# A change to a kernel

A Trainium2 kernel in raw Bass. Each change is traced through the code before it is run; then its result is given, and at the end why.

## The inputs

The reference program's inputs, by name, type and shape:

~~~text
x: float32 [2, 1024, 256]
ctx_1024: float32 [2, 64, 256]
L0_attn_W_in: float32 [256, 64]
L0_attn_b_in: float32 [64]
L0_attn_W_gate: float32 [256, 256]
L0_attn_b_gate: float32 [256]
L0_attn_W_out: float32 [256, 256]
L0_attn_b_out: float32 [256]
L0_attn_A: float32 [64, 64]
L0_attn_Bm: float32 [64, 64]
L0_attn_C: float32 [256, 64]
L0_attn_D: float32 [256, 64]
L0_xattn_Wq: float32 [256, 256]
L0_xattn_bq: float32 [256]
L0_xattn_Wk: float32 [256, 256]
L0_xattn_bk: float32 [256]
L0_xattn_Wv: float32 [256, 256]
L0_xattn_bv: float32 [256]
L0_xattn_Wo: float32 [256, 256]
L0_xattn_bo: float32 [256]
L0_ffn_Wr: float32 [256, 8]
L0_ffn_br: float32 [8]
L0_ffn_W_up: float32 [4, 256, 682]
L0_ffn_b_up: float32 [4, 682]
L0_ffn_W_down: float32 [8, 682, 256]
L0_ffn_b_down: float32 [8, 256]
~~~

## The kernel

This version passes the check below. Parts that the changes do not touch are left out, as marked.

~~~python
from contextlib import ExitStack
import concourse.bass as bass
from concourse import mybir
def decoder_block(
    nc, x, ctx, w_in, b_in, w_gate, b_gate, w_out, b_out, a_mat, b_mat, c_mat, d_mat,
    wq, bq, wk, bk, wv, bv, wo, bo, wr, br, w_up, b_up, w_down, b_down, out,
):
# ... lines 8 to 13 stand in the diff
    KC = D // P
    TOK = B * T
    L = 8
    CH = T // L
    NT = TOK // P
    NB = 4
    BLK = TOK // NB
    TPB = BLK // P
    NS = w_in.shape[1]
    SE = ctx.shape[1]
    DK = 16
    HD = D // DK
    PR = HD // 2
    E = wr.shape[1]
    TOP = TOK // E
    NG = w_up.shape[0]
    GS = E // NG
    F = w_up.shape[2]
    FC = -(-F // P)
    FP = FC * P
    FR = F - (FC - 1) * P
    assert 3 * FR + 2 == P
    RW = D + E
    EPS = 1e-5
    SCALE = DK ** -0.5
# ... lines 39 to 44 stand in the diff
    UNITS = range(LAG["z1"], NT + LAG["lg"] + 1)
    LEVELS = [1 << k for k in range(7)]
    SOFTMAX_AT = (slice(0, NT - TPB), slice(NT - TPB, NT))
    es = ExitStack()
    with es:
        def dram(name, shape):
            return nc.dram_tensor(name, shape, F32, kind="Internal").ap()
        routed = dram("routed_rows", (TOK, RW))
# ... lines 53 to 59 stand in the diff
            if at is None:
                at = top[0]
                top[0] += size
            assert at + size <= 229344, (name, at + size)
            t = nc.alloc_sbuf_tensor_at(name, shape, dt, offset=at)
            offset_of[name] = at
            end_of[name] = at + size
            return t
        offset_of, end_of = {}, {}
        ident = place("ident", [P, P], F32)
        ones_f = place("ones_f", [P, P], F32)
        ones_r = place("ones_r", [P, P], F32R)
        ones_b = place("ones_b", [P, P], BF16)
# ... lines 73 to 78 stand in the diff
        col_i = place("col_i", [P, P], I32)
        col_f = place("col_f", [P, P], F32)
        colm_i = place("colm_i", [P, P], I32)
        col7_f = place("col7_f", [P, P], F32)
        half_mask = place("half_mask", [P, 2], F32)
        mask_hi3 = place("mask_hi3", [P, 8], F32)
        mask_lo3 = place("mask_lo3", [P, 8], F32)
        mask_16 = place("mask_16", [P, 16], F32)
        steps = place("steps", [P, ROUNDS, 8], F32)
        first = place("first", [P, 2, 4], F32)
        low_count = place("low_count", [P, 3], BF16)
        reset_g = place("reset_g", [P, E, NT], BF16)
        reset_e = place("reset_e", [P, E * B, NT // B], BF16)
        tok_i = place("tok_i", [P, NT], I32)
        junk_m = place("junk_m", [P, 1], F32)
# ... lines 94 to 100 stand in the diff
        edge = place("edge", [P, 4], F32)
        row_f = place("row_f", [P, 1], F32)
        stack_low = place("stack_low", [P, 2], F32)
        stack_sign = place("stack_sign", [P, 2], F32)
        stack_one = place("stack_one", [P, 2], F32)
        b_in_c = place("b_in_c", [P, 1], F32)
        b_gate_c = place("b_gate_c", [P, KC], F32)
        bq_c = place("bq_c", [P, KC], F32)
        bk_c = place("bk_c", [P, KC], F32)
        bv_all = place("bv_all", [P, D], F32)
        br_all = place("br_all", [P, E], F32)
        b_up_c = place("b_up_c", [P, NG, FC], F32)
        wr_s = place("wr_s", [P, KC, 32], F32)
        LGT = place("LGT", [P, P], F32)
        bn6 = place("bn6", [P, 3 * NT, 6], F32)
# ... lines 116 to 189 left out
        idx = place("idx", [P, NT], I32)
# ... lines 191 to 195 left out
        OHH = place("OHH", [P, NT, 16, E], F16, offset_of["MH"])
        OHL = place("OHL", [P, NT, 16, E], F16, end_of["OHH"])
        OHT = place("OHT", [P, NT, 16, E], F16, end_of["OHL"])
        token_b = place("token_b", [P, NT, P], F16, end_of["OHT"])
# ... lines 200 to 208 left out
        row_id = place("row_id", [P, TOK], I32, offset_of["Y"])
# ... lines 210 to 217 left out
        bits = place("bits", [P, 2, P], I32)
# ... lines 219 to 221 left out
        junk = place("junk", [P, 2, P], BF16)
        junk_a = place("junk_a", [P, P], BF16)
        junk_n = place("junk_n", [P, 3], BF16)
        cand = place("cand", [P, ROUNDS + 1, 4], F32)
        follow = place("follow", [P, ROUNDS, 4], F32)
        over = place("over", [P, ROUNDS], F32)
        high_end = place("high_end", [P, 4], F32)
        cnt = place("cnt", [P, ROUNDS, 3], BF16)
        low_end = place("low_end", [P, 4], I32)
        thr_i = place("thr_i", [P, 1], I32)
        junk_f = place("junk_f", [P, 2, 72], F32)
        rt = place("rt", [P, E], F32)
        gt = place("gt", [P, E, NT], BF16)
        ge = place("ge", [P, E, NT], BF16)
# ... lines 236 to 246 stand in the diff
        assert top[0] <= end_of["ML"]
        bank = [es.enter_context(nc.psum_tensor(f"bank{k}", [P, 512], F32)) for k in range(8)]
        step_table = bank[7][:, 256:256 + 8 * ROUNDS].rearrange("p (r j) -> p r j", j=8)
        high_part = bank[7][:, 384:385].bitcast(I32)
        ident_e = bank[7][:, 392:392 + E]
        def sem(name):
            return es.enter_context(nc.semaphore(name))
        filled = [sem(f"filled{k}") for k in range(8)]
        moved = [sem(f"moved{k}") for k in range(8)]
        def live(g, stage):
            return 0 <= g - LAG[stage] < NT
        def batch_of(g, later):
            t = g - LAG["lg"] - later
            return t // TPB if 0 <= t < NT and t % TPB == TPB - 1 else None
# ... lines 261 to 365 left out
        product("pg", 4)
# ... lines 367 to 370 left out
        expert_steps = [("gt", 0)]
        for e in range(E):
# ... lines 373 to 375 left out
            if 0 < e < E - 1:
                expert_steps.append(("gt", e + 1))
            expert_steps.append(("up", e, 1))
            if e == 0:
                expert_steps.append(("gt", 1))
# ... lines 381 to 383 left out
        for step in expert_steps:
            if step[0] == "up":
                product(step, UP_BANKS[(step[1] * FPAIRS + step[2]) % len(UP_BANKS)])
            if step == ("gt", 0):
                product("first_rows", 3)
            if step[0] == "gt":
# ... lines 390 to 395 left out
        def bank_of(name):
            return bank[turn_of[name][0]]
        def wait_filled(eng, name):
            k, u = turn_of[name]
            eng.wait_ge(filled[k], u + 1)
        def wait_moved(eng, name):
            k, u = turn_of[name]
            eng.wait_ge(moved[k], u + 1)
# ... lines 404 to 409 left out
        def sem_filled(name):
            return filled[turn_of[name][0]]
        def sem_moved(name):
            return moved[turn_of[name][0]]
# ... lines 414 to 431 left out
            sem(n) for n in ("kf_made", "kh_made", "kl_made", "ks_in", "sel_made", "vb_made", "vb_init")]
        KS_IN = 16 * 3 * (PR // KC)
        ln_stats, ln_var, ln_pool, ln_scale = sem("ln_stats"), sem("ln_var"), sem("ln_pool"), sem("ln_scale")
        ln3_shift, ln1_out, ln2_out = sem("ln3_shift"), sem("ln1_out"), sem("ln2_out")
        ln2_out_dve = sem("ln2_out_dve")
        ln3_out, ln3_out_dve = sem("ln3_out"), sem("ln3_out_dve")
        step_made = sem("step_made")
        q_hi, qs_in = sem("q_hi"), [sem("qs_in0"), sem("qs_in1")]
        bo_added = sem("bo_added")
        rec_made = sem("rec_made")
        low_digit, sel_in, qm_made, qm_in = \
            sem("low_digit"), sem("sel_in"), sem("qm_made"), [sem("qm_in0"), sem("qm_in1")]
        nm_hi, nm_made = sem("nm_hi"), sem("nm_made")
        ath_made = sem("ath_made")
        lm_made, ex_made, s2_made, routed_made = [
# ... lines 447 to 454 stand in the diff
        wu_in, wd_in = [sem("wu_in0"), sem("wu_in1")], [sem("wd_in0"), sem("wd_in1")]
        wd_masked, wu_zero, stack_masks = sem("wd_masked"), sem("wu_zero"), sem("stack_masks")
        wu_hi, wu_lo_pool, wu_lo_dve = sem("wu_hi"), sem("wu_lo_pool"), sem("wu_lo_dve")
        wd_hi, wd_lo, wd_lo_dve = sem("wd_hi"), sem("wd_lo"), sem("wd_lo_dve")
        fth_made = sem("fth_made")
        mid_made, mh_made = sem("mid_made"), sem("mh_made")
        y_in = [sem(f"y_in{q}") for q in range(NT // 2)]
        y_out = sem("y_out")
        rows_ready, rows_made = sem("rows_ready"), sem("rows_made")
        outh_made = sem("outh_made")
        dve_step, act_step, pool_step = sem("dve_step"), sem("act_step"), sem("pool_step")
        def chain(eng, s):
            count = [0]
            def link(ins):
                count[0] += 1
                ins.then_inc(s, 1)
                eng.wait_ge(s, count[0])
# ... lines 472 to 476 left out
        def _(sp):
# ... lines 478 to 486 left out
            with nc.allow_non_contiguous_dma(reason="short bias columns"):
                sp.dma_start(b_gate_c[:], b_gate.rearrange("(c p) -> p c", p=P)).then_inc(bias1_in, 16)
                sp.dma_start(b_out_all[:], b_out.rearrange("(a n) -> a n", a=1).to_broadcast([P, D]))\
# ... lines 490 to 495 left out
                sp.dma_start(bv_all[:], bv.rearrange("(a n) -> a n", a=1).to_broadcast([P, D])).then_inc(kv_in, 16)
# ... lines 497 to 499 left out
            with nc.allow_non_contiguous_dma(reason="short bias columns"):
                sp.dma_start(bo_all[:], bo.rearrange("(a n) -> a n", a=1).to_broadcast([P, D]))\
                    .then_inc(bias2_in, 16)
                sp.dma_start(br_all[:], br.rearrange("(a n) -> a n", a=1).to_broadcast([P, E]))\
# ... lines 504 to 522 left out
            for n in range(NB):
# ... lines 524 to 539 left out
                sp.dma_start(QS[KQ:P, r, 2:PR, :].bitcast(F32),
                             NMT[0:32, r:r + 1, :].to_broadcast([32, PR - 2, BLK]).bitcast(F32))\
# ... lines 542 to 552 left out
            def load_down(e):
# ... lines 554 to 563 left out
                sp.dma_start(WDR[3 * FR:P, e % 2, FC - 1, :], b_down[e:e + 1, :].to_broadcast([2, D]))\
# ... lines 565 to 597 left out
        def _(pool):
# ... lines 599 to 601 left out
            pool.memset(ones_b[:], 1.0).then_inc(ones_made, 1)
            link(pool.memset(ident[:], 0.0))
            pool.affine_select(out=ident[:], in_=ident[:], compare_op=ALU.not_equal, fill=1.0,
# ... lines 605 to 607 left out
            pool.tensor_copy(mx_s[NS:P, NS:P], ident[NS:P, NS:P]).then_inc(mx_made, 1)
# ... lines 609 to 623 left out
            link(pool.memset(reset_g[:], 1.0))
            link(pool.memset(reset_g[:, :, 0:1], 0.0))
            link(pool.memset(reset_e[:], 1.0))
            link(pool.memset(reset_e[:, :, 0:1], 0.0))
# ... lines 628 to 647 left out
            link(pool.tensor_tensor(stack_low[:, 0:1], edge[:, 0:1], edge[:, 1:2], ALU.subtract))
            link(pool.tensor_tensor(stack_low[:, 1:2], edge[:, 1:2], edge[:, 2:3], ALU.subtract))
            link(pool.tensor_tensor(stack_low[:, 1:2], stack_low[:, 1:2], edge[:, 3:4], ALU.add))
            link(pool.tensor_scalar(stack_sign[:], stack_low[:], -2.0, 1.0, ALU.mult, ALU.add))
            pool.tensor_tensor(stack_sign[:, 0:1], stack_sign[:, 0:1], edge[:, 2:3], ALU.subtract)\
# ... lines 653 to 655 left out
            for n in range(NB):
                wait_filled(pool, ("xt", n, KC - 1))
                xs = X[:, TPB * n:TPB * (n + 1), 0:D]
                pool.tensor_tensor(xs, xs, b_out_all[:].unsqueeze(1).to_broadcast([P, TPB, D]), ALU.add)\
                    .then_inc(xb_added, 1)
            pool.wait_ge(head_masks, 1)
            for c in range(KC):
                wait_moved(pool, ("kt", c))
                for b in range(B):
                    pool.tensor_tensor(
                        KM[:, b, c], kt_s[:, c, b * SE:(b + 1) * SE].unsqueeze(1).to_broadcast([P, HD // KC, SE]),
                        mask_hi3[:].unsqueeze(2).to_broadcast([P, HD // KC, SE]), ALU.mult).then_inc(km_made, 1)
# ... lines 668 to 670 left out
            pool.tensor_tensor(kl_s[:], kf_s[:], kh_s[:].bitcast(F32), ALU.subtract).then_inc(kl_made, 1)
            pool.wait_ge(kl_made, 1)
            def scale(k, width=1, shifted=True):
                at = slice(k, k + width)
                pool.wait_ge(ln_var, k + width)
                link(pool.tensor_scalar(var_eps[:, at].unsqueeze(2), mean_var[:, at, 1:2], EPS, None, ALU.add))
# ... lines 677 to 679 left out
                if shifted:
                    pool.tensor_scalar(shift[:, k:k + 1], mean_var[:, k, 0:1], rstd[:, k:k + 1], -1.0,
                                       ALU.mult, ALU.mult).then_inc(ln_scale, 1)
            for g in UNITS:
# ... lines 684 to 686 left out
                if n is not None:
# ... lines 688 to 691 left out
                    pool.tensor_tensor(xs, xs, bo_all[:].unsqueeze(1).to_broadcast([P, TPB, D]), ALU.add)\
                        .then_inc(bo_added, 1)
                if live(g, "z2"):
# ... lines 695 to 697 left out
                    if t < BY_POOL:
                        pool.tensor_scalar(X[:, t, 0:D], X[:, t, 0:D], mean_var[:, k, 0:1], rstd[:, k:k + 1],
                                           ALU.subtract, ALU.mult).then_inc(ln2_out, 1)
            phase2_over(pool)
            pool.memset(WUR[:, :, :, F + 2 * FR:FP], 0.0).then_inc(wu_zero, 1)
            def up_low(g):
                pool.wait_ge(wu_hi, g + 1)
                pool.tensor_tensor(WUL[:, g % 2], WUR[:, g % 2], WUH[:, g % 2].bitcast(F32), ALU.subtract)\
                    .then_inc(wu_lo_pool, 1)
            def down_low(e):
# ... lines 708 to 711 left out
                pool.tensor_scalar(last, last, stack_low[:, 1:2], None, ALU.mult).then_inc(wd_masked, 1)
                pool.tensor_tensor(WDL[:, e % 3, 0:FC - 1], WDR[:, e % 2, 0:FC - 1],
                                   WDH[:, e % 3, 0:FC - 1].bitcast(F32), ALU.subtract)
                pool.wait_ge(wd_masked, e + 1)
                pool.tensor_tensor(WDL[:, e % 3, FC - 1], last, WDH[:, e % 3, FC - 1].bitcast(F32), ALU.add)\
# ... lines 717 to 730 left out
            for e in range(E - 1):
                if e:
                    pool.wait_ge(scattered[e - 1], 32)
                for h in range(2):
                    wait_moved(pool, ("dn", e, h))
                    pool.indirect_dma_start(
                        summed, bass.IndirectOffsetOnAxis(ap=idx[:, 2 * e + h:2 * e + h + 1].bitcast(U32), axis=0),
                        OUT[:, (2 * e + h) % 4, :], None, compute_op=ALU.add).then_inc(scattered[e], 16)
# ... lines 739 to 741 left out
        def _(act):
# ... lines 743 to 759 left out
            for n in range(NB):
# ... lines 761 to 769 left out
                act.activation(TW[:, n + 1, :], bank[5][0:NS, 0:NS], ACT.Copy).then_inc(moved[5], 1)
# ... lines 771 to 778 left out
            for i in range(L):
                if POWER_AT.get(i, 256) < 256:
                    m = POWER_AT[i]
                    wait_filled(act, ("tw", m))
                    act.activation(TW[:, 4 + i, :], bank[5][0:NS, 0:NS], ACT.Copy).then_inc(moved[5], 1)
                if i == 0:
                    act.wait_ge(bias1_in, 16 * 3)
                if i == 1:
                    wait_filled(act, "cd")
                    act.activation(cdt_s[:], bank[0][:, 0:D], ACT.Copy).then_inc(moved[0], 1)
                    wait_filled(act, "ctx")
                    for c in range(KC):
                        got = bank[1][:, c * P:(c + 1) * P].rearrange("p (b s) -> p b s", b=B)
                        last = act.activation(ctd_s[:, c], got.unsqueeze(2).to_broadcast([P, B, 2, SE]), ACT.Copy)
                    last.then_inc(moved[1], 1)
                if i == 4:
                    wait_filled(act, "w1")
                    act.activation(W1[:], bank[3][:, 0:D], ACT.Copy).then_inc(moved[3], 1)
# ... lines 797 to 801 left out
            for k in range(len(LEVELS)):
# ... lines 803 to 805 left out
                if k in KT_AT:
                    c = KT_AT[k]
                    wait_filled(act, ("kt", c))
                    act.activation(kt_s[:, c], bank[c][:, 0:B * SE], ACT.Identity, bias=bk_c[:, c:c + 1])\
                        .then_inc(moved[c], 1)
# ... lines 811 to 842 left out
            for g in UNITS:
                n = block_of(g, "x1t")
                if n is not None:
                    for c in range(KC):
# ... lines 847 to 850 left out
                        act.activation(X1[n][:, c], bank[c][:], ACT.Copy).then_inc(moved[c], 1)
# ... lines 852 to 855 left out
                for half in range(2):
# ... lines 857 to 859 left out
                    if half == 0 and block_of(g, "nmt") is not None:
# ... lines 861 to 870 left out
                        act.activation(QS[KQ:P, n % 2, 0, :], bank[0][0:32, :], ACT.Copy).then_inc(qm_made, 1)
                        act.activation(NMT[0:32, n % 2, :], bank[0][0:32, :], ACT.Copy).then_inc(moved[0], 1)
# ... lines 873 to 933 left out
            def tokens_spread(part):
                at = slice(part * NT // 2, (part + 1) * NT // 2)
                act.activation(token_b[:, at], token_f[:, at].unsqueeze(2).to_broadcast([P, NT // 2, P]), ACT.Copy)\
# ... lines 937 to 973 left out
            for step in expert_steps:
                e = step[1]
                if step[0] == "gt":
# ... lines 977 to 992 left out
            for h in range(2):
                wait_filled(act, ("dn", E - 1, h))
                act.activation(OUTH[:, h], bank[3 + h][:, 0:D], ACT.Copy, scale=XG[:, NT - 2 + h, D + E - 1:D + E])\
# ... lines 996 to 999 left out
        def _(pe):
            order = [0] * 8
            def turn(name):
# ... lines 1003 to 1005 left out
                if u:
                    pe.wait_ge(moved[k], u)
                return bank[k]
# ... lines 1009 to 1017 left out
            def keep_busy(b, n):
                for _ in range(n):
                    pe.matmul(bank[b][:, :], ones_b[:], ones_b[:].unsqueeze(1).to_broadcast([P, 4, P]),
                              start=True, stop=True)
            ALLP = slice(None)
            def power(m):
# ... lines 1024 to 1032 left out
                pe.matmul(o[0:NS, 0:width * NS], TW[:, l, :], rhs, start=True, stop=True).then_inc(filled[4], 1)
                if m < 256:
                    o = turn(("tw", m))
                    pe.matmul(o[0:NS, 0:NS], own, TW[:, l, :], start=True, stop=True).then_inc(filled[5], 1)
            def x_transposed(n):
                pe.wait_ge(x_in[n], 16)
                for c in range(KC):
                    o = turn(("xt", n, c))
                    for s in range(TPB):
                        last = pe.transpose(o[:, s * P:(s + 1) * P], X[:, TPB * n + s, c * P:(c + 1) * P], ident[:])
# ... lines 1043 to 1047 left out
            for n in range(NB):
                if n + 1 < NB:
                    x_transposed(n + 1)
                if n == 0:
                    pe.wait_ge(ab_in, 48)
                    o = turn("ab")
                    pe.transpose(o[0:NS, 0:P], ab_s[:, :], ident[:]).then_inc(filled[3], 1)
# ... lines 1055 to 1063 left out
            def scan_constants():
                pe.wait_ge(cd_in, 32)
                o = turn("cd")
                for c in range(KC):
                    last = pe.transpose(o[:, c * P:(c + 1) * P], cd_s[:, c, :], ident[:])
                last.then_inc(filled[0], 1)
                pe.wait_ge(kv_in, 80)
                o = turn("ctx")
                for c in range(KC):
                    last = pe.transpose(o[:, c * P:(c + 1) * P], ctx_s[:, c * P:(c + 1) * P], ident[:])
                last.then_inc(filled[1], 1)
            def output_weight():
# ... lines 1076 to 1078 left out
                pe.matmul(o[:, 0:D], mx_s[:], cdt_s[:], start=True, stop=True).then_inc(filled[3], 1)
# ... lines 1080 to 1109 left out
            for k, d in enumerate(LEVELS):
# ... lines 1111 to 1121 left out
                if k in KT_AT:
# ... lines 1123 to 1128 left out
                    last.then_inc(filled[m], 1)
                if k in V_AT:
# ... lines 1131 to 1135 left out
                    last.then_inc(filled[4 + b], 1)
# ... lines 1137 to 1169 left out
            def transposed(n):
                pe.wait_ge(ln1_out, TPB * (n + 1))
                for c in range(KC):
                    o = turn(("x1t", n, c))
                    for s in range(TPB):
                        last = pe.transpose(o[:, s * P:(s + 1) * P], X[:, TPB * n + s, c * P:(c + 1) * P], ident[:])
                    last.then_inc(filled[c], 1)
# ... lines 1177 to 1193 left out
            def maxima_transposed(n):
                pe.wait_ge(nm_made, TPB * (n + 1))
                o = turn(("nmt", n))
                for s in range(TPB):
                    last = pe.transpose(o[0:32, s * P:(s + 1) * P],
                                        NMS[:, n % 2, s].rearrange("p j l h -> p (j l h)").bitcast(F32), ident[:])
                last.then_inc(filled[0], 1)
# ... lines 1201 to 1226 left out
            def attention_transposed(t):
                wait_moved(pe, ("pv", t))
                o = turn(("att", t))
                for c in range(KC):
                    last = pe.transpose(o[:, c * P:(c + 1) * P], ATT[:, t % TPB, c * P:(c + 1) * P], ident[:])
# ... lines 1232 to 1238 left out
            def x2_transposed(t):
                pe.wait_ge(*((ln2_out, t + 1) if t < BY_POOL else (ln2_out_dve, t - BY_POOL + 1)))
                o = turn(("x2t", t))
                for c in range(KC):
                    last = pe.transpose(o[:, c * P:(c + 1) * P], X[:, t, c * P:(c + 1) * P], ident[:])
# ... lines 1244 to 1256 left out
            def logits_transposed(n):
                o = turn(("lgt", n))
                wait_moved(pe, ("lg", n))
                pe.transpose(o[:, 0:P], LGT[:], ident[:]).then_inc(sem_filled(("lgt", n)), 1)
# ... lines 1261 to 1297 left out
                if g - LAG["x2t"] == NT - 1:
                    logits(NB - 1, range(TPB - 1))
                if live(g, "x2t"):
                    x2_transposed(g - LAG["x2t"])
            pe.wait_ge(s2_made, 2)
            o = turn("st")
            pe.transpose(o[:, 0:P], S2[:].rearrange("p t e -> p (t e)"), ident[:]).then_inc(filled[0], 1)
            pe.wait_ge(masks_made, 1)
            for r in range(ROUNDS):
                o = turn(("tot", r))
                pe.matmul(o[:, 0:3], same_expert[:], low_count[:], start=True, stop=False)
                pe.wait_ge(cnt_act, r + 1)
                pe.wait_ge(cnt_made, r + 1)
                pe.matmul(o[:, 0:3], same_expert[:], cnt[:, r, :], start=False, stop=True)\
                    .then_inc(sem_filled(("tot", r)), 1)
# ... lines 1313 to 1332 stand in the diff
                    pe.wait_ge(onehot_made, 2 * t // NT + 1)
                last = pe.matmul(o[:, 0:P], OHH[:, t].rearrange("p s e -> p (s e)"),
                                 OHT[:, t].rearrange("p s e -> p (s e)"), start=(t == 0), stop=(t == NT - 1))
            last.then_inc(filled[6], 1)
            pe.wait_ge(lh_made, 1)
            o = turn("idx")
            pe.matmul(o[:, 0:16], lh[:].rearrange("p a l -> p (a l)"), mask_16[:], start=True, stop=True)\
                .then_inc(filled[7], 1)
            def tokens(e):
                if e == 0:
                    o = turn("first_rows")
                    pe.wait_ge(first_rows_in, 16)
                    for c in range(KC):
                        last = pe.transpose(o[:, c * P:(c + 1) * P], XG[:, 0, c * P:(c + 1) * P], ident[:])
                    last.then_inc(sem_filled("first_rows"), 1)
                o = turn(("gt", e))
                pe.wait_ge(gathered[e], 16 if e == 0 else 32)
                for c in range(KC):
                    for h in range(1 if e == 0 else 0, 2):
                        last = pe.transpose(o[:, (2 * c + h) * P:(2 * c + h + 1) * P],
                                            XG[:, 2 * e + h, c * P:(c + 1) * P], ident[:])
                last.then_inc(sem_filled(("gt", e)), 1)
            def up(e, p):
                g = e // GS
                if p == 0:
# ... lines 1358 to 1362 left out
                    else:
                        wait_moved(pe, ("gt", e))
                o = turn(("up", e, p))
                for i in range(2):
                    f = 2 * p + i
                    cols = slice(f * P, (f + 1) * P)
                    if (e, p, i) == (0, 0, 0):
                        for n, (w, x) in enumerate(((WUH, FTH), (WUL, FTH), (WUH, FTL))):
                            if x is FTL:
                                wait_moved(pe, "first_rows")
                                wait_moved(pe, ("gt", e))
# ... lines 1374 to 1381 left out
            def down(e):
                pe.wait_ge(wd_hi, e + 1)
                wait_down_low(pe, e)
                for h, p in ((0, 0), (1, 0), (0, 1), (0, 2), (1, 1), (1, 2)):
# ... lines 1386 to 1389 left out
                    for f in range(2 * p, 2 * p + 2):
# ... lines 1391 to 1394 left out
                        else:
                            pe.matmul(o[:, 0:D], ML[:, e % 4, f, cols], WDL[:, e % 3, f], start=False, stop=True)\
                                .then_inc(filled[3 + h], 1)
# ... lines 1398 to 1400 left out
            for kind, *at in expert_steps:
                {"gt": tokens, "up": up, "dn": down}[kind](*at)
# ... lines 1403 to 1406 left out
            for q in range(NT // 2):
                o = turn(("sum", q))
                for i in range(2):
# ... lines 1410 to 1415 left out
                    if q >= BY_PE:
                        if i == 0:
                            pe.wait_ge(y_in[q], 16)
                        last = pe.matmul(o[:, at], ident[:], Y[:, 2 * q + i, :], start=False, stop=True)
                last.then_inc(sem_filled(("sum", q)), 1)
        @block.vector
        def _(dve):
            link = chain(dve, dve_step)
            def low(w, src, n):
                dve.wait_ge(w_hi, n)
                dve.tensor_tensor(w[1][:], src[:], w[0][:].bitcast(F32), ALU.subtract).then_inc(w_lo, 1)
            low(WIN, win_s, 1)
            def x_low(n):
                for c in range(KC):
                    dve.wait_ge(xh_made, KC * n + c + 1)
                    dve.tensor_tensor(XL[:, n, c], bank_of(("xt", n, c))[:], XH[:, n, c].bitcast(F32), ALU.subtract)\
                        .then_inc(sem_moved(("xt", n, c)), 1)
            def head_rows():
                dve.wait_ge(pool_consts, 1)
                dve.tensor_scalar(pbits[:, 0:1], pidx[:], 4, 1, ALU.logical_shift_right, ALU.bitwise_and)
                dve.tensor_scalar(pbits[:, 1:2], pidx[:], 4, None, ALU.logical_shift_right)
# ... lines 1437 to 1444 left out
            dve.tensor_copy(mx_s[0:NS, :], bank[3][0:NS, 0:P]).then_inc(moved[3], 1)
            wait_moved(dve, "ab")
            dve.tensor_copy(TW[:, 0, :], mx_s[0:NS, 0:NS]).then_inc(tw1_made, 1)
            for n in range(NB):
# ... lines 1449 to 1453 left out
                wait_filled(dve, ("pw", m))
                width = m if m < L else 1
                to = PW[:, m + 1:2 * m + 1, :] if m < L else PB[:, 0:1, :]
                dve.tensor_copy(to, bank[4][0:NS, 0:width * NS].rearrange("p (k n) -> p k n", n=NS))\
                    .then_inc(moved[4], 1)
            low(WG, wg_s, 2)
            def masks(part):
                if part == 0:
                    for k, (sh, m) in ((2, (0, 7)), (4, (3, 7)), (5, (6, 1))):
                        dve.tensor_scalar(pbits[:, k:k + 1], pidx[:], sh, m, ALU.logical_shift_right,
                                          ALU.bitwise_and)
                    dve.tensor_scalar(colm_i[:], col_i[:], 7, None, ALU.bitwise_and)
                    dve.tensor_scalar(col8_i[:], col_i[:], 3, None, ALU.logical_shift_right)
                    link(dve.tensor_copy(pf[:, 6:7], pidx[:]))
                if part == 1:
# ... lines 1469 to 1474 stand in the diff
                                          ALU.add)
                    dve.tensor_scalar(pf[:, 1:2], pf[:, 2:3], 2.0, pf[:, 5:6], ALU.mult, ALU.add)
                    link(dve.tensor_copy(col7_f[:], colm_i[:]))
                if part == 2:
                    link(dve.tensor_copy(step_f[:], tok_i[:]))
                    for b in range(B):
                        at = slice(b * NT // B, (b + 1) * NT // B)
                        dve.tensor_scalar(token_f[:, at], step_f[:, at], chunk_start[:, b:b + 1], None, ALU.add)
                if part == 4:
                    dve.tensor_copy(digit_b[:], col8_i[:].rearrange("p (s e) -> p s e", e=E))
                    dve.tensor_scalar(mask_own[:], col_f[:, 0:E], pf[:, 2:3], None, ALU.is_equal)
                    dve.tensor_scalar(same_expert[:], col7_f[:], pf[:, 2:3], None, ALU.is_equal)
                    dve.tensor_scalar(before_b[:], col_f[:], pf[:, 6:7], None, ALU.is_gt)
                if part == 5:
                    dve.tensor_scalar(mask_lo3[:], col_f[:, 0:8], pf[:, 4:5], None, ALU.is_equal)
                    dve.tensor_scalar(mask_16[:], col_f[:, 0:16], pf[:, 1:2], None, ALU.is_equal)
                if part >= 6:
                    a, b, sh = ((1, 2, 2), (2, 4, 4), (4, 8, 8), (8, ROUNDS, 16))[part - 6]
                    link(dve.tensor_scalar(steps[:, a:b, :], steps[:, 0:b - a, :], 2.0 ** -sh, None, ALU.mult))
                if part == 9:
                    dve.tensor_scalar(junk_m[:], col_f[:, 0:1], 0.0, None, ALU.mult).then_inc(masks_made, 1)
# ... lines 1496 to 1499 left out
            for i in range(L):
# ... lines 1501 to 1505 left out
                if i in POWER_AT:
                    wait_filled(dve, ("pw", POWER_AT[i]))
                    dve.tensor_copy(PB[:, i, :], bank[4][0:NS, 0:NS]).then_inc(moved[4], 1)
                between_steps(i)
            for k, d in enumerate(LEVELS):
# ... lines 1511 to 1516 left out
                dve.tensor_tensor(HS[:, :, 1 + d:CH + 1], HS[:, :, 1 + d:CH + 1],
                                  bank_of(name)[0:NS, 0:B * (CH - d)].rearrange("p (b c) -> p b c", b=B), ALU.add)\
                    .then_inc(sem_moved(name), 1)
                if k in V_AT:
# ... lines 1521 to 1524 left out
                    got, bias = [w.rearrange("p (j h d) -> p j h d", j=PR, h=2) for w in (bank[4 + b][:, 0:D], bv_all[:])]
                    dve.tensor_tensor(VB[0:SE, b, :, 0, 0:DK], got[0:SE, :, 0, :], bias[0:SE, :, 0, :], ALU.add)\
                        .then_inc(vb_made, 1)
                    dve.tensor_tensor(VB[SE:P, b, :, 1, 0:DK], got[SE:P, :, 1, :], bias[SE:P, :, 1, :], ALU.add)\
                        .then_inc(moved[4 + b], 1)
            wait_moved(dve, ("carry", len(LEVELS) - 1))
            dve.tensor_copy(hu4[:, :, 0, :], HS[:, :, 0:CH]).then_inc(h_start, 1)
            for q in range(4):
# ... lines 1533 to 1537 left out
                dve.tensor_tensor(to, to, got, ALU.add).then_inc(sem_moved(name), 1)
            def gated(n):
                for c in range(KC):
                    wait_filled(dve, ("y", n, c))
                    wait_moved(dve, ("gate", 2 * n + c))
                    dve.tensor_tensor(G[:, n, c], bank_of(("y", n, c))[:], G[:, n, c], ALU.mult)\
# ... lines 1544 to 1546 left out
            def add(which, t, name):
# ... lines 1548 to 1551 left out
                dve.tensor_tensor(r, bank_of(name)[:, 0:D], r, ALU.add).then_inc(sem_moved(name), 1)
# ... lines 1553 to 1576 left out
            def maxima_low(t):
                dve.wait_ge(nm_hi, t + 1)
                ns = NMS[:, t // TPB % 2, t % TPB]
                dve.tensor_tensor(ns[:, :, 1, :], by_pair(t), ns[:, :, 0, :].bitcast(F32), ALU.subtract)\
                    .then_inc(nm_made, 1)
            def biased(n):
# ... lines 1583 to 1586 left out
                dve.tensor_tensor(lgt[:, TPB * n:TPB * n + TPB, :], got,
                                  br_all[:].unsqueeze(1).to_broadcast([P, TPB, E]), ALU.add)\
                    .then_inc(sem_moved(("lgt", n)), 1)
            LATE = NT - 3
            def second_normalise(t):
                k = norm_at[2, t]
                dve.wait_ge(ln_pool, k + 1)
                dve.tensor_scalar(X[:, t, 0:D], X[:, t, 0:D], mean_var[:, k, 0:1], rstd[:, k:k + 1],
                                  ALU.subtract, ALU.mult).then_inc(ln2_out_dve, 1)
            def largest(part):
# ... lines 1597 to 1599 left out
                dve.tensor_tensor(lm[:, at], lgt[:, at], mxl[:, at].unsqueeze(2).to_broadcast([P, at.stop - at.start, E]),
                                  ALU.subtract).then_inc(lm_made, 1)
            def probabilities(part):
                at = SOFTMAX_AT[part]
                dve.wait_ge(ex_made, part + 1)
                link(dve.tensor_reduce(sm[:, at], ex[:, at], AX.X, ALU.add))
                link(dve.reciprocal(rcp[:, at], sm[:, at]))
                dve.tensor_tensor(S2[:, at], ex[:, at], rcp[:, at].unsqueeze(2).to_broadcast([P, at.stop - at.start, E]),
                                  ALU.mult).then_inc(s2_made, 1)
            def weighted_sums(t):
                return bank_of(("pv", t))[:, 0:34 * PR].rearrange("p (h d) -> p h d", d=DK + 1)
            def inverse_sums(t):
                wait_filled(dve, ("pv", t))
                dve.reciprocal(REC[:, t % 2, :].unsqueeze(2), weighted_sums(t)[:, :, DK:DK + 1]).then_inc(rec_made, 1)
            def attended(t):
# ... lines 1615 to 1617 left out
                dve.tensor_tensor(ATT[:, t % TPB, :].rearrange("p (h d) -> p h d", d=DK), weighted_sums(t)[:, :, 0:DK],
                                  REC[:, t % 2, :].unsqueeze(2).to_broadcast([P, HD, DK]), ALU.mult)\
                    .then_inc(sem_moved(("pv", t)), 1)
            for g in UNITS:
                z1, mx, pv, z2 = [g - LAG[k] for k in ("z1", "mx", "pv", "z2")]
                if live(g, "z1"):
                    add(1, z1, ("z1", z1))
# ... lines 1625 to 1648 left out
                for c in range(KC):
                    n = block_of(g - c, "q")
                    if n is not None:
                        dve.wait_ge(q_hi, KC * n + c + 1)
                        dve.scalar_tensor_tensor(QL[:, n % 2, c], bank_of(("q", n, c))[:], bq_c[:, c:c + 1],
                                                 QH[:, n % 2, c].bitcast(F32), ALU.add, ALU.subtract)\
# ... lines 1655 to 1657 left out
                if live(g, "att"):
                    t = g - LAG["att"]
                    dve.wait_ge(ath_made, t + 1)
                    dve.tensor_tensor(ATL[:, t % 2].rearrange("p c k -> p (c k)"), bank_of(("att", t))[:, 0:D],
                                      ATH[:, t % 2].rearrange("p c k -> p (c k)").bitcast(F32), ALU.subtract)\
                        .then_inc(sem_moved(("att", t)), 1)
                if live(g, "z2"):
                    add(2, z2, ("z2", z2))
# ... lines 1666 to 1684 left out
            dve.tensor_copy(ident_e, ident[:, 0:E])
# ... lines 1686 to 1688 left out
            found = bank[0][:, 0:P].bitcast(I32)
            link(dve.tensor_scalar(bits[:, 0], found, 16, 16, ALU.logical_shift_right, ALU.logical_shift_left))
            dve.tensor_copy(HV[:], bits[:, 0]).then_inc(cand_made, 1)
            for r in range(ROUNDS):
                dve.wait_ge(cand_made, r + 1)
                values = HV if r < HIGH_ROUNDS else XV
                for j in range(2):
                    last = dve.tensor_scalar(junk[:, j, :], values[:], cand[:, r, j:j + 1], 0.0, ALU.is_ge,
                                             ALU.add, accum_out=cnt[:, r, j:j + 1])
                last.then_inc(cnt_made, 1)
                link(dve.tensor_tensor(follow[:, r], cand[:, r, :], step_table[:, r, 4:8], ALU.add))
                if r == 0:
                    dve.tensor_scalar(bits[:, 1], found, 0xFFFF, None, ALU.bitwise_and).then_inc(moved[0], 1)
# ... lines 1702 to 1706 left out
                if r > 1:
                    dve.tensor_copy(junk_f[:], bank[7][:, 256:328].unsqueeze(1).to_broadcast([P, 2, 72]))
                name = ("tot", r)
                wait_filled(dve, name)
                dve.tensor_scalar(junk_n[:], bank_of(name)[:, 0:3], TOP - 0.5, 0.0, ALU.is_ge, ALU.add,
# ... lines 1712 to 1715 left out
                last = dve.scalar_tensor_tensor(reached, step_table[:, r, 0:4], over[:, r:r + 1], follow[:, r],
                                                ALU.mult, ALU.add)
                if r + 1 == HIGH_ROUNDS:
                    link(last)
                    dve.wait_ge(rest_made, 1)
                    last = dve.scalar_tensor_tensor(XV[:], HV[:], high_end[:, 3:4], LV[:], ALU.subtract, ALU.add)
                last.then_inc(cand_made, 1)
            dve.wait_ge(cand_made, ROUNDS + 1)
            link(dve.tensor_tensor(thr_i[:], high_part, low_end[:, 3:4], ALU.bitwise_or))
            dve.tensor_scalar(rt[:], ident_e, thr_i[:].bitcast(F32), None, ALU.mult)\
                .then_inc(rt_made, 1)
            probs = S2[:].rearrange("p t e -> p e t")
            limit = bank[3][:, 0:E].unsqueeze(2).to_broadcast([P, E, NT])
            flat = lambda t: t[:].rearrange("p e t -> p (e t)")
            wait_filled(dve, "thr")
# ... lines 1731 to 1757 stand in the diff
                one_hot(OHL, 1, b).then_inc(low_digit, 1)
                one_hot(OHH, 0, b)
                dve.wait_ge(low_digit, b + 1)
                dve.wait_ge(step_made, b + 1)
                dve.tensor_tensor(flat3(OHT, b), flat3(OHL, b),
                                  token_b[:, b * h:(b + 1) * h].rearrange("p t s -> p (t s)"), ALU.mult)\
                    .then_inc(onehot_made, 1)
            wait_filled(dve, "ids")
            dve.tensor_tensor(ym[:], bank[6][:, 0:P].rearrange("p (s e) -> p s e", e=E),
                              mask_own[:].unsqueeze(1).to_broadcast([P, 16, E]), ALU.mult).then_inc(moved[6], 1)
            wait_moved(dve, "ids")
            link(dve.tensor_reduce(lk[:], ym[:], AX.X, ALU.add))
            dve.tensor_tensor(lh[:], lk[:].unsqueeze(1).to_broadcast([P, 8, 16]),
                              mask_lo3[:].unsqueeze(2).to_broadcast([P, 8, 16]), ALU.mult).then_inc(lh_made, 1)
            wait_filled(dve, "idx")
            dve.tensor_copy(idx[:], bank[7][:, 0:16]).then_inc(moved[7], 1)
            dve.wait_ge(stack_masks, 1)
            def experts_out(e):
                for h in range(2):
# ... lines 1777 to 1780 left out
                    dve.tensor_scalar(OUT[:, s % 4, :], bank[3 + h][:, 0:D], XG[:, s, D + e:D + e + 1], None,
                                      ALU.mult).then_inc(moved[3 + h], 1)
            def middle_low(e, p):
# ... lines 1784 to 1786 left out
                if p < FPAIRS - 1:
                    fs = slice(2 * p, 2 * p + 2)
                    dve.tensor_tensor(ML[:, e % 4, fs], mid, MH[:, e % 4, fs].bitcast(F32), ALU.subtract)\
                        .then_inc(sem_moved(("up", e, p)), 1)
                else:
                    dve.tensor_tensor(ML[:, e % 4, FC - 2], mid[:, 0], MH[:, e % 4, FC - 2].bitcast(F32), ALU.subtract)
                    dve.scalar_tensor_tensor(ML[:, e % 4, FC - 1], mid[:, 1], stack_low[:, 0:1],
                                             MH[:, e % 4, FC - 1].bitcast(F32), ALU.mult, ALU.add)\
                        .then_inc(sem_moved(("up", e, p)), 1)
            def down_low(e):
                dve.wait_ge(wd_hi, e + 1)
                dve.tensor_tensor(WDL[:, e % 3, 0:FC - 1], WDR[:, e % 2, 0:FC - 1],
                                  WDH[:, e % 3, 0:FC - 1].bitcast(F32), ALU.subtract)
                dve.scalar_tensor_tensor(WDL[:, e % 3, FC - 1], WDR[:, e % 2, FC - 1], stack_low[:, 1:2],
                                         WDH[:, e % 3, FC - 1].bitcast(F32), ALU.mult, ALU.add)\
                    .then_inc(wd_lo_dve, 1)
            for step in expert_steps:
                e = step[1]
                if step[0] == "gt":
                    got = bank_of(step)[:, :].rearrange("p (c n) -> p c n", c=KC)
                    if e == 0:
                        dve.wait_ge(fth_made, 1)
                        dve.tensor_tensor(FTL[:, 0, :, 0:P], bank_of("first_rows")[:, 0:TOP].rearrange("p (c n) -> p c n", c=KC),
                                          FTH[:, 0, :, 0:P].bitcast(F32), ALU.subtract).then_inc(sem_moved("first_rows"), 1)
                    dve.wait_ge(fth_made, e + 2)
                    at = slice(P if e == 0 else 0, TOP)
                    dve.tensor_tensor(FTL[:, e % 4, :, at], got[:, :, at], FTH[:, e % 4, :, at].bitcast(F32),
                                      ALU.subtract).then_inc(sem_moved(step), 1)
                if step[0] == "up":
# ... lines 1816 to 1818 left out
                    if step[2] == 2 and e % GS == 0 and e // GS + 1 < NG:
                        g = e // GS + 1
                        dve.wait_ge(wu_hi, g + 1)
                        dve.tensor_tensor(WUL[:, g % 2], WUR[:, g % 2], WUH[:, g % 2].bitcast(F32),
                                          ALU.subtract).then_inc(wu_lo_dve, 1)
# ... lines 1824 to 1831 left out
            for h in range(2):
                dve.wait_ge(outh_made, h + 1)
                dve.scalar_tensor_tensor(OUTL[:, h], bank[3 + h][:, 0:D], XG[:, NT - 2 + h, D + E - 1:D + E],
                                         OUTH[:, h].bitcast(F32), ALU.mult, ALU.subtract).then_inc(moved[3 + h], 1)
            def last_sum(q):
                if q < BY_PE:
# ... lines 1838 to 1840 left out
                    dve.tensor_tensor(r, bank_of(("sum", q))[:], r, ALU.add).then_inc(sem_moved(("sum", q)), 1)
# ... lines 1842 to 1855 left out
            def last_shift(group):
# ... lines 1857 to 1859 left out
                dve.scalar_tensor_tensor(shift[:, at].unsqueeze(2), mean_var[:, at, 0:1], -1.0,
                                         rstd[:, at].unsqueeze(2), ALU.mult, ALU.mult).then_inc(ln3_shift, 1)
            def last_normalise(group):
                t0, count = LAST_GROUPS[group]
                dve.wait_ge(ln_pool, 2 * NT + group + 1)
                for t in range(t0, t0 + count):
                    k = 2 * NT + t
                    dve.tensor_scalar(Y[:, t, :], added(t), mean_var[:, k, 0:1], rstd[:, k:k + 1],
                                      ALU.subtract, ALU.mult).then_inc(ln3_out_dve, 1)
# ... lines 1869 to 1896 left out
~~~

## The check

Each version is built for the chip and then run in the instruction-level simulator with its race detector on. The run must end, and the outputs must be finite and agree with the reference within bounds. A version can fail by a data race, a semaphore race, a deadlock, NaN or inf, wrong values, a read of memory that it has not written, or a refusal by the build. The simulator fills memory that was never written with NaN and refuses most reads of bytes that still belong to an earlier tile.

## Change 1, to the kernel above

~~~diff
--- before.py
+++ after.py
@@ -8,6 +8,7 @@
     F32, F32R, BF16 = mybir.dt.float32, mybir.dt.float32r, mybir.dt.bfloat16
     F16 = mybir.dt.float16
     I32, U32 = mybir.dt.int32, mybir.dt.uint32
+    I16 = mybir.dt.int16
     ALU, ACT, AX = mybir.AluOpType, mybir.ActivationFunctionType, mybir.AxisListType
     B, T, D = x.shape
     P = 128
@@ -39,6 +40,7 @@
     ROUNDS = 15
     HIGH_ROUNDS = 7
     KQ = 3 * 32
+    FAR = 4096
     LAG = {"z1": -5, "mx": 2, "nmt": 6, "sc": 7, "pv": 11, "att": 12, "z2": 13, "x2t": 15, "lg": 16}
     LOW_BY_DVE = 2
     BY_POOL = 8
@@ -53,7 +55,7 @@
         summed = dram("summed_rows", (TOK, D))
         top = [16512]
         def place(name, shape, dt, at=None):
-            size = 2 if dt in (BF16, F16) else 4
+            size = 2 if dt in (BF16, F16, I16) else 4
             for s in shape[1:]:
                 size *= s
             size = -(-size // 32) * 32
@@ -73,6 +75,7 @@
         ident_b = place("ident_b", [P, P], BF16)
         same_expert = place("same_expert", [P, P], BF16)
         before_b = place("before_b", [P, P], BF16)
+        taken_b = place("taken_b", [P, P], BF16)
         pidx = place("pidx", [P, 1], I32)
         pbits = place("pbits", [P, 8], I32)
         pf = place("pf", [P, 8], F32)
@@ -94,7 +97,7 @@
         step_f = place("step_f", [P, NT], F32)
         chunk_start = place("chunk_start", [P, B], F32)
         col8_i = place("col8_i", [P, P], I32)
-        digit_b = place("digit_b", [P, 16, E], F16)
+        digit_b = place("digit_b", [P, 16, E], I16)
         token_f = place("token_f", [P, NT], F32)
         warm = place("warm", [P, 1], F32)
         mask_own = place("mask_own", [P, E], F32)
@@ -236,11 +239,9 @@
         eq = place("eq", [P, E, NT], BF16)
         cig = place("cig", [P, E, NT], BF16)
         cie = place("cie", [P, E * B, NT // B], BF16)
-        cxg = place("cxg", [P, E, NT], BF16)
-        cxe = place("cxe", [P, E, NT], BF16)
-        sl = [place(f"sl{k}", [P, E, NT], F32) for k in range(5)]
-        sl_i = place("sl_i", [P, 3, E, NT], I32)
-        sl_f = place("sl_f", [P, 2, NT, E], F16)
+        slot_g = place("slot_g", [P, E, NT], F32)
+        slot = place("slot", [P, NT, E], I16)
+        digits = place("digits", [P, 2, NT, E], I16)
         ym = place("ym", [P, 16, E], F32)
         lk = place("lk", [P, 16], F32)
         lh = place("lh", [P, 8, 16], F32)
@@ -447,8 +448,8 @@
             sem(n) for n in ("lm_made", "ex_made", "s2_made", "routed_made")]
         routed_out, summed_out = sem("routed_out"), sem("summed_out")
         cand_made, cnt_act, rest_made = sem("cand_made"), sem("cnt_act"), sem("rest_made")
-        cnt_made, rt_made, prefix_in, slots_made, onehot_made, lh_made = [
-            sem(n) for n in ("cnt_made", "rt_made", "prefix_in", "slots_made", "onehot_made", "lh_made")]
+        cnt_made, rt_made, above_in, equal_in, onehot_made, lh_made = [
+            sem(n) for n in ("cnt_made", "rt_made", "above_in", "equal_in", "onehot_made", "lh_made")]
         gathered = [sem(f"gathered{e}") for e in range(E)]
         first_rows_in = sem("first_rows_in")
         scattered = [sem(f"scattered{e}") for e in range(E)]
@@ -1313,20 +1314,23 @@
             pe.wait_ge(rt_made, 1)
             o = turn("thr")
             pe.matmul(o[:, 0:E], ones_f[:], rt[:], start=True, stop=True).then_inc(filled[3], 1)
-            pe.wait_ge(prefix_in, 1)
+            pe.wait_ge(above_in, 1)
             rows_g = cig[:, :, NT - 1:NT].to_broadcast([P, E, NT])
             rows_e = cie[:, :, NT // B - 1:NT // B].to_broadcast([P, E * B, NT // B])
             flat = lambda t: t[:].rearrange("p e t -> p (e t)")
             o = turn("pg")
             pe.matmul(o[:, 0:P], before_b[:], rows_g, start=True, stop=False)
-            pe.matmul(o[:, 0:P], ident_b[:], flat(cxg), start=False, stop=True).then_inc(filled[4], 1)
+            pe.matmul(o[:, 0:P], taken_b[:], flat(gt), start=False, stop=False)
+            pe.matmul(o[:, 0:P], ident_b[:], flat(cig), start=False, stop=True).then_inc(filled[4], 1)
             o = turn("pe")
-            pe.matmul(o[:, 0:P], before_b[:], rows_e, start=True, stop=False)
-            pe.matmul(o[:, 0:P], ident_b[:], flat(cxe), start=False, stop=False)
+            pe.matmul(o[:, 0:P], ones_b[:], rows_g, start=True, stop=False)
+            pe.matmul(o[:, 0:P], taken_b[:], flat(eq), start=False, stop=False)
+            pe.wait_ge(equal_in, 1)
+            pe.matmul(o[:, 0:P], before_b[:], rows_e, start=False, stop=False)
             second = o[:, 0:P].rearrange("p (e b j) -> p e b j", e=E, b=B)[:, :, 1, :]
             first_rows = cie[:].rearrange("p (e b) j -> p e b j", b=B)[:, :, 0, NT // B - 1:NT // B]
             pe.matmul(second, ones_b[:], first_rows.to_broadcast([P, E, NT // B]), start=False, stop=False)
-            pe.matmul(o[:, 0:P], ones_b[:], rows_g, start=False, stop=True).then_inc(filled[5], 1)
+            pe.matmul(o[:, 0:P], ident_b[:], flat(cie), start=False, stop=True).then_inc(filled[5], 1)
             o = turn("ids")
             for t in range(NT):
                 if t % (NT // 2) == 0:
@@ -1469,6 +1473,7 @@
                     dve.tensor_copy(pf[:, 2:3], pbits[:, 2:3])
                     dve.tensor_copy(pf[:, 4:6], pbits[:, 4:6])
                     link(dve.tensor_copy(ident_b[:], ident[:]))
+                    dve.tensor_scalar(taken_b[:], ident[:], -float(FAR), None, ALU.mult)
                 if part == 3:
                     for b in range(B):
                         dve.tensor_scalar(chunk_start[:, b:b + 1], pf[:, 6:7], float(L), float(b * T), ALU.mult,
@@ -1731,27 +1736,22 @@
             dve.tensor_tensor(gt[:], probs, limit, ALU.is_gt)
             dve.tensor_tensor(ge[:], probs, limit, ALU.is_ge).then_inc(moved[3], 1)
             wait_moved(dve, "thr")
-            dve.tensor_tensor(eq[:], ge[:], gt[:], ALU.subtract)
-            link(dve.tensor_tensor_scan(flat(cig), flat(reset_g), flat(gt), 0.0, ALU.mult, ALU.add))
-            link(dve.tensor_tensor_scan(flat(cie), flat(reset_e), flat(eq), 0.0, ALU.mult, ALU.add))
-            link(dve.tensor_tensor(cxg[:], cig[:], gt[:], ALU.subtract))
-            dve.tensor_tensor(flat(cxe), flat(cie), flat(eq), ALU.subtract).then_inc(prefix_in, 1)
-            dve.tensor_scalar(sl[2][:], ge[:], -4096.0, 4096.0, ALU.mult, ALU.add)
+            link(dve.tensor_tensor(eq[:], ge[:], gt[:], ALU.subtract))
+            dve.tensor_tensor_scan(flat(cig), flat(reset_g), flat(gt), 0.0, ALU.mult, ALU.add).then_inc(above_in, 1)
+            dve.tensor_tensor_scan(flat(cie), flat(reset_e), flat(eq), 0.0, ALU.mult, ALU.add).then_inc(equal_in, 1)
             wait_filled(dve, "pg")
-            dve.tensor_tensor(flat(sl[0]), bank[4][:, 0:P], flat(gt), ALU.mult).then_inc(moved[4], 1)
+            dve.tensor_scalar(flat(slot_g), bank[4][:, 0:P], FAR - 1.0, None, ALU.add).then_inc(moved[4], 1)
             wait_filled(dve, "pe")
-            dve.tensor_tensor(flat(sl[1]), bank[5][:, 0:P], flat(eq), ALU.mult).then_inc(moved[5], 1)
+            wait_moved(dve, "pg")
+            dve.scalar_tensor_tensor(slot[:].rearrange("p t e -> p e t"), bank[5][:, 0:P].rearrange("p (e t) -> p e t", e=E),
+                                     FAR - 1.0, slot_g[:], ALU.add, ALU.min).then_inc(moved[5], 1)
             wait_moved(dve, "pe")
-            link(dve.tensor_tensor(sl[3][:], sl[0][:], sl[1][:], ALU.add))
-            link(dve.tensor_tensor(sl_i[:, 0], sl[3][:], sl[2][:], ALU.add))
-            dve.tensor_scalar(sl_i[:, 1], sl_i[:, 0], 4, None, ALU.logical_shift_right)
-            link(dve.tensor_scalar(sl_i[:, 2], sl_i[:, 0], 15, None, ALU.bitwise_and))
-            dve.tensor_copy(sl_f[:], sl_i[:, 1:3].rearrange("p k e t -> p k t e")).then_inc(slots_made, 1)
-            dve.wait_ge(slots_made, 1)
+            link(dve.tensor_scalar(digits[:, 1], slot[:], 15, None, ALU.bitwise_and))
+            dve.tensor_scalar(digits[:, 0], slot[:], 4, None, ALU.logical_shift_right)
             h = NT // 2
             def one_hot(out, k, b):
                 at = slice(b * h, (b + 1) * h)
-                return dve.tensor_tensor(out[:, at], sl_f[:, k, at, :].unsqueeze(2).to_broadcast([P, h, 16, E]),
+                return dve.tensor_tensor(out[:, at], digits[:, k, at, :].unsqueeze(2).to_broadcast([P, h, 16, E]),
                                          digit_b[:].unsqueeze(1).to_broadcast([P, h, 16, E]), ALU.is_equal)
             flat3 = lambda t, b: t[:, b * h:(b + 1) * h].rearrange("p t s e -> p (t s e)")
             for b in range(B):
~~~

### Trace

1. The hunks in order.
 - `I16` is added, `FAR = 4096` is added, and `place` sizes I16 at 2 bytes.
 - `taken_b` [P,P] BF16 is new; `digit_b` goes from F16 to I16.
 - `cxg`, `cxe`, `sl`, `sl_i` and `sl_f` go; `slot_g` F32, `slot` I16 and `digits` I16 come.
 - Semaphores `prefix_in` and `slots_made` become `above_in` and `equal_in`.
 - PE: the "pg" group (bank 4) and the "pe" group (bank 5) get new terms and a second wait.
 - DVE masks: `taken_b = ident * -4096`.
 - DVE slots: two scans, one add, one fused add/min, two digit operations, then `one_hot` on `digits`.

2. Space. `taken_b` adds 256 bytes per partition early on. With P=128 and E*NT=128, `cxg`, `cxe`, `sl`, `sl_i` and `sl_f` release 512+2560+1536+512 = 5120 bytes, and `slot_g`, `slot` and `digits` take 512+256+512 = 1280. `digit_b` keeps its 256. The late tail shrinks; the regions in between move by 256, and their total cannot be formed from the printed lines.

3. Is `taken_b` ready for PE? It is written in masks after `link(dve.tensor_copy(ident_b[:], ident[:]))`. PE waits `masks_made` (part 9) and then `above_in`, both signalled by later DVE instructions. The Trainium skill's TensorE page states DVE is strict FIFO, and a signalled, much later instruction follows this write, with many waits on completed DVE work between. -4096 is exact in BF16. `ident` is already an input of the instruction just before. Closed.

4. Is the arithmetic right for a token above the threshold? "pg" is before + (-4096) + cig, with cig inclusive. Adding 4095 gives before + cig - 1, the old exclusive prefix. With the first such token, 0 + 1 - 4096 + 4095 = 0. For a token not above, slot_g is at least 4095.

5. For an equal token, "pe" is total_g - 4096 + before_e + (batch 0 total if b=1) + cie, then +4095: total_g + exclusive rank. A non-equal token gives at least 4095. The `min` picks the valid one, since `gt` and `eq` are disjoint. A neither-token stays at 4095 or more, whose high digit is at least 255 and matches none of 0..15. An equal token past the 256th slot has high digit 16 or more and is also dropped. The largest values are a few thousand above 4095 at most, inside int16. Values agree with the old ones.

6. Accumulation flags. "pg" has start on its first matmul over columns 0:128, then two without start. "pe" starts with `ones_b`/`rows_g` over all 128 columns; the partial `second` write follows without start; `flat(cie)` ends it. The bits are set everywhere before `second`, so it adds. Closed.

7. Are the PE reads of `gt`, `eq`, `cig` and `cie` ordered? `gt` completes before `wait_moved(dve, "thr")` passes. `eq` is under `link`, so it is complete before the scans are issued. `cig` is signalled by `above_in`. `cie` is read only after `pe.wait_ge(equal_in, 1)`: `rows_e`, `first_rows` and `flat(cie)` all stand below that wait. Closed.

8. Could this deadlock? DVE issues both scans before `wait_filled(dve, "pg")`; PE needs 1 and 1. Each semaphore has one increment and one waiter. Bank 4 is released by the `slot_g` write, bank 5 by the `slot` write. No cycle.

9. Operands. `scalar_tensor_tensor` reads one PSUM tensor (bank 5) and one SBUF tensor (`slot_g`), so the one-PSUM-input rule holds. All outputs are in SBUF. Bitwise and shift run int16 to int16; `is_equal` takes two int16 inputs to F16. `digit_b` is 0..15 from `col8_i`. Closed as far as the printed rules go.

10. Same-engine reads in the slot part. `slot_g` is written with `moved[4]`; `wait_moved(dve, "pg")` stands before its read. `slot` carries `moved[5]`; `wait_moved(dve, "pe")` stands before both digit operations. `digits[:, 1]` is under `link`, so it is complete before the next instruction.

11. What covers `digits[:, 0]`? It is issued after that link: `dve.tensor_scalar(digits[:, 0], slot[:], 4, None, ALU.logical_shift_right)`, with no increment. The removed code signalled `slots_made` on its last conversion and waited for it. Trip b=0: `one_hot(OHL, 1, 0).then_inc(low_digit, 1)` reads `digits[:, 1]`; `one_hot(OHH, 0, 0)` reads `digits[:, 0, 0:8]`. The first wait after the write is `dve.wait_ge(low_digit, b + 1)`, which comes after the OHH instruction. Trip b=1 comes after that wait and is covered.

12. Does the OHL instruction between them order the pair? The Trainium skill's VectorE page says DRAIN is not a visibility fence and that a same-engine read-after-write needs care; it reports that one intervening op removed the staleness as measured. That is an observation about silicon, not a semaphore edge. The neighbouring `link` on `eq`, also separated from its DVE reader by one scan, shows the code itself putting a wait on such a pair. For a detector that asks for a semaphore between the write and the read, the b=0 pair on `digits[:, 0]` has none.

13. Weighing. Values, flags, PE waits and dtypes hold. The one open access is OHH at b=0 reading `digits[:, 0]` without any wait on its writer, present on every schedule. The forecast is a data race; the remaining chance of a pass rests on the intervening instruction being accepted as ordering.

Verdict before the run: it fails with a data race (chance of passing: 24 in 100).

### Result

The version failed with a data race.

~~~text
RaceCondition: Single-core race (core 0)
READ(digits_213) without proper synchronization with prior op WRITE(digits_213) which is DVE instruction #436, but this READ is only synchronized with DVE instructions through #435.
Prior Instruction I-4511 : DVE TensorScalarPtr wait:S[dve_step]>=36 out=[dt.int16@digits_213_set:[[256, 128], [1, 128]]] in=[dt.int16@slot_212_set:[[128, 128], [1, 128]], 4] op0=AluOpType.logical_shift_right reverse0=False op1=AluOpType.bypass reverse1=False apply_transpose=False is_tensor_scalar_addr=False is_scalar_tensor_tensor=False is_tensor_tensor_scan=False negate_second_output=False 
Current Instruction I-4513 : DVE TensorTensor out=[dt.float16@OHH_172_set:[[2048, 128], [1, 1024]]] in=[dt.int16@digits_213_set:[[256, 128], [8, 8], [0, 16], [1, 8]], dt.int16@digit_b_78_set:[[128, 128], [0, 8], [1, 128]]] op=AluOpType.is_equal 
~~~

## Trying a fix

Steps 11 and 12 found this fault. The write I-4511, DVE instruction #436, is the shift into `digits[:, 0]`; the read I-4513 is `one_hot(OHH, 0, 0)`, synchronized only through #435, the linked `bitwise_and`. A repair must make DVE wait for #436 before I-4513.

~~~diff
--- before.py
+++ after.py
@@ -1748,5 +1748,5 @@
             wait_moved(dve, "pe")
             link(dve.tensor_scalar(digits[:, 1], slot[:], 15, None, ALU.bitwise_and))
-            dve.tensor_scalar(digits[:, 0], slot[:], 4, None, ALU.logical_shift_right)
+            link(dve.tensor_scalar(digits[:, 0], slot[:], 4, None, ALU.logical_shift_right))
             h = NT // 2
             def one_hot(out, k, b):
~~~

`link` gives the shift an increment of `dve_step` and makes DVE wait for it, so both halves of `digits` are complete before the first `one_hot`. The count is kept by `chain`, and only DVE is seen to use it, so no total elsewhere shifts. The remaining risk is a fault that the race hid: the int16 bit operations, or the fused add and min written as int16. Steps 4 to 10 make these unlikely. Chance of passing: 86 in 100.

The patched version passed the check.

The run confirms that the added `link` gives the read the ordering it lacked, and that no further fault stops the check; the patched version was not run on a chip. The patch cures the fault. It orders one instruction more than the fault needs: `one_hot(OHL, 1, 0)` reads only `digits[:, 1]`, yet now waits for the `digits[:, 0]` write too. `link` puts its wait directly after the shift; an increment on the shift with its wait just before `one_hot(OHH, 0, b)` would leave OHL out.

## Why change 1 failed

The rule comes from the message: a DVE read needs a wait or an explicit drain that covers the earlier DVE write, and queue position does not count. Before the change, both digits were written by one `dve.tensor_copy(sl_f[:], ...)`, and `dve.wait_ge(slots_made, 1)` covered it before any `one_hot`.

On a chip this pair is likely harmless (not run). The Trainium skill's VectorE page reports that one intervening DVE op removed the stale read in its measurement, and OHL is such an op. That is an observation, not a guarantee.

The trace in hindsight. The forecast was right and by the true cause. Step 11 decided it, and step 12 rightly set the intervening OHL aside as no semaphore edge.

The recount agrees: 5120 bytes released, 1280 taken, 0 + 1 - 4096 + 4095 = 0, and 4095 shifted right by 4 is 255.

The result settles the doubt of step 13 about whether the intervening instruction counts as ordering. The patched version keeps the `taken_b` terms, the flags and the int16 operands, so what steps 2 and 9 left open did not stop the check. Step 2 rested partly on left-out lines.

To carry over. When a change splits one signalled write into two and waits only for the first, look for a wait that covers the second write before its first reader, even when that reader is on the same Vector queue. An unrelated instruction between them is no edge for this checker.
